# A change to a kernel

A Trainium2 kernel in Tile. Each change is traced through the code before it is run; then its result is given, and at the end why.

## The inputs

The reference program's inputs, by name, type and shape:

~~~text
x: float32 [1, 4096, 512]
ctx_1024: float32 [1, 3202, 512]
itok_BxS2_4_31999: int32 [1, 3202]
ctxb_2048x64: float32 [1, 3202, 64]
L0_xattn_A: float32 [64, 64]
L0_xattn_Bmat: float32 [512, 64]
L0_xattn_Cmat: float32 [64, 512]
L0_xattn_W_in: float32 [512, 512]
L0_xattn_b_in: float32 [512]
L0_xattn_W_qkv: float32 [1536, 512]
L0_xattn_b_qkv: float32 [1536]
L0_xattn_W_o: float32 [512, 512]
L0_xattn_b_o: float32 [512]
L0_xattn_W_prog: float32 [512, 64]
L0_xattn_b_prog: float32 [512]
L0_xattn_g1: float32 [512]
L0_xattn_beta1: float32 [512]
L0_xattn_g2: float32 [512]
L0_xattn_beta2: float32 [512]
~~~

## The kernel

This version passes the check below.

~~~python
from contextlib import ExitStack
import concourse.bass as bass
import concourse.tile as tile
from concourse import mybir
from concourse.masks import make_identity
from concourse._compat import with_exitstack
F32 = mybir.dt.float32
BF16 = mybir.dt.bfloat16
I32 = mybir.dt.int32
AF = mybir.ActivationFunctionType
ALU = mybir.AluOpType
AX = mybir.AxisListType
PSUM = bass.MemoryType.PSUM
DRAM = bass.MemoryType.DRAM
T, S2, H, NH, HD, NS = 4096, 3202, 512, 8, 64, 64
P = 128
NC = H // P
NCH = 26
CK = 124
NDC = NCH // 2
GC = 4
QB = 512
NQB = T // QB
NT = QB // P
QU = QB // 2
LAG = 2
EPS = 1e-5
L = 16
WARM = 8
NCK = T // L // 2
TOL = 2.0**-21
def keys(c):
    return CK if c < GC else CK - 1
def key0(c):
    return c * (CK - 1) + min(c, GC)
@with_exitstack
def xattn_ssm_kernel(
    ctx: ExitStack,
    tc: tile.TileContext,
    x: bass.AP,
    ctx_in: bass.AP,
    ctxb: bass.AP,
    at: bass.AP,
    bmat: bass.AP,
    cmat: bass.AP,
    w_in: bass.AP,
    b_in: bass.AP,
    wqkv_t: bass.AP,
    b_qkv: bass.AP,
    wo_t: bass.AP,
    b_o: bass.AP,
    wprog_t: bass.AP,
    b_prog: bass.AP,
    g1: bass.AP,
    beta1: bass.AP,
    g2: bass.AP,
    beta2: bass.AP,
    out: bass.AP,
):
    nc = tc.nc
    dram = ctx.enter_context(tc.tile_pool(name="dram", bufs=1, space=DRAM))
    x1d = dram.tile([T, H], F32, name="x1d")
    kd = dram.tile([NC, NDC, P, 2 * CK], F32, name="kd")
    vd = dram.tile([NC, NDC, CK, 2, P], F32, name="vd")
    const = ctx.enter_context(tc.tile_pool(name="const", bufs=1))
    u = const.tile([P, L, NCK], F32, name="u")
    ident = const.tile([P, P], F32, name="ident")
    make_identity(nc, ident)
    ones = const.tile([P, HD], F32, name="ones")
    nc.vector.memset(ones, 1.0)
    neg_half = const.tile([P, 1], F32, name="neg_half")
    nc.gpsimd.memset(neg_half, -0.5)
    sel = const.tile([4, 4, P], F32, name="sel")
    nc.vector.tensor_copy(sel, ident[:4, :4].unsqueeze(2).to_broadcast([4, 4, P]))
    g1s = const.tile([P, NC], F32, name="g1s")
    be1s = const.tile([P, NC], F32, name="be1s")
    g2s = const.tile([P, NC], F32, name="g2s")
    be2s = const.tile([P, NC], F32, name="be2s")
    bqkv = const.tile([P, 3 * NC], F32, name="bqkv")
    for t, src in ((g1s, g1), (be1s, beta1), (g2s, g2), (be2s, beta2), (bqkv, b_qkv)):
        nc.sync.dma_start(t, src)
    wc = const.tile([P, NC, NS], F32, name="wc")
    bu = const.tile([P, 1], F32, name="bu")
    rowb = const.tile([P, H], F32, name="rowb")
    modb = const.tile([P, H], F32, name="modb")
    a_t = const.tile([P, P], F32, name="a_t")
    nc.vector.memset(a_t, 0.0)
    actx = ctx.enter_context(ExitStack())
    kv = actx.enter_context(tc.tile_pool(name="kv", bufs=1))
    wq = kv.tile([P, NC, H], F32, name="wq")
    wo = kv.tile([P, NC, H], F32, name="wo")
    ln = actx.enter_context(tc.tile_pool(name="ln", bufs=2))
    def normalize(xt, n, name):
        st = ln.tile([P, nc.vector.BN_STATS_DIM], F32, tag="st", name=f"st_{name}")
        nc.vector.bn_stats(st[:n], xt[:n])
        mv = ln.tile([P, nc.vector.BN_AGGR_DIM], F32, tag="mv", name=f"mv_{name}")
        nc.vector.bn_aggr(mv[:n], st[:n])
        ve = ln.tile([P, 1], F32, tag="ve", name=f"ve_{name}")
        nc.gpsimd.tensor_scalar(ve[:n], mv[:n, 1:2], EPS, None, ALU.add)
        rstd = ln.tile([P, 1], F32, tag="rstd", name=f"rstd_{name}")
        nc.gpsimd.tensor_tensor(rstd[:n], ve[:n], neg_half[:n], ALU.pow)
        nmr = ln.tile([P, 1], F32, tag="nmr", name=f"nmr_{name}")
        nc.gpsimd.tensor_scalar(
            nmr[:n], mv[:n, 0:1], rstd[:n], -1.0, ALU.mult, ALU.mult
        )
        xh = ln.tile([P, H], F32, tag="xh", name=f"xh_{name}")
        nc.scalar.activation(
            xh[:n], xt[:n], AF.Identity, bias=nmr[:n], scale=rstd[:n]
        )
        return xh
    def transposed(pool, tag, dst, xh, n, name, copy):
        tp = pool.tile([P, NC, P], F32, tag=tag, name=f"tp_{name}")
        for c in range(NC):
            nc.tensor.transpose(
                tp[:, c, :n], xh[:n, c * P : (c + 1) * P], ident[:n, :n]
            )
        copy(dst, tp[:, :, :n])
    prep = ExitStack()
    kps = prep.enter_context(tc.tile_pool(name="kps", bufs=2, space=PSUM))
    wp = prep.enter_context(tc.tile_pool(name="wkv", bufs=1))
    cin = prep.enter_context(tc.tile_pool(name="cin", bufs=3))
    ctp = prep.enter_context(tc.tile_pool(name="cT", bufs=2))
    wk = wp.tile([P, NC, H], F32, name="wk")
    wv = wp.tile([P, NC, H], F32, name="wv")
    wsrc = wqkv_t.rearrange("(c p) o -> p c o", p=P)
    nc.scalar.dma_start(wk, wsrc[:, :, H : 2 * H])
    nc.scalar.dma_start(wv, wsrc[:, :, 2 * H : 3 * H])
    nc.scalar.dma_start(wq, wsrc[:, :, 0:H])
    nc.scalar.dma_start(wo, wo_t.rearrange("(c p) o -> p c o", p=P))
    bias = const.tile([P, 3 * NC], F32, name="bias")
    for k, w in ((1, wk), (2, wv), (0, wq)):
        pb = kps.tile([P, 512], F32, tag="t", name=f"pb_{k}")
        for o in range(NC):
            for i in range(NC):
                nc.tensor.matmul(
                    pb[:, o : o + 1],
                    w[:, i, o * P : (o + 1) * P],
                    be1s[:, i : i + 1],
                    start=(i == 0),
                    stop=(i == NC - 1),
                )
        nc.vector.tensor_tensor(
            bias[:, k * NC : (k + 1) * NC],
            pb[:, :NC],
            bqkv[:, k * NC : (k + 1) * NC],
            ALU.add,
        )
        for i in range(NC):
            nc.vector.tensor_scalar(
                w[:, i, :], w[:, i, :], g1s[:, i : i + 1], None, ALU.mult
            )
    nc.vector.tensor_scalar(bias[:, :NC], bias[:, :NC], HD**-0.5, None, ALU.mult)
    for g in range(0, NCH, GC):
        chunks = range(g, min(g + GC, NCH))
        k0 = key0(g)
        n_g = sum(keys(c) for c in chunks)
        ct = ctp.tile([P, NC, GC * CK], F32, tag="ct", name=f"ct_{g}")
        for c in chunks:
            n, o = keys(c), key0(c) - k0
            xt = cin.tile([CK, H], F32, tag="cx", name=f"cx_{c}")
            nc.sync.dma_start(xt[:n], ctx_in[key0(c) : key0(c) + n, :])
            xh = normalize(xt, n, f"c{c}")
            copy = nc.vector.tensor_copy if c % 2 else nc.scalar.copy
            transposed(kps, "t", ct[:, :, o : o + n], xh, n, f"c{c}", copy)
            pv = kps.tile([P, 512], F32, tag="v", name=f"pv_{c}")
            for i in range(NC):
                nc.tensor.matmul(
                    pv[:n, :H],
                    ct[:, i, o : o + n],
                    wv[:, i, :],
                    start=(i == 0),
                    stop=(i == NC - 1),
                )
            vs = cin.tile([CK, NC, P], F32, tag="vs", name=f"vs_{c}")
            nc.scalar.copy(vs[:n], pv[:n, :H])
            nc.sync.dma_start(
                vd[:, c // 2, :n, c % 2, :].rearrange("h p d -> p h d"), vs[:n]
            )
        for hp in range(NC):
            pk = kps.tile([P, 512], F32, tag="k", name=f"pk_{g}_{hp}", bufs=3)
            for i in range(NC):
                nc.tensor.matmul(
                    pk[:, :n_g],
                    wk[:, i, hp * P : (hp + 1) * P],
                    ct[:, i, :n_g],
                    start=(i == 0),
                    stop=(i == NC - 1),
                )
            ks = cin.tile([P, GC * CK], F32, tag="ks", name=f"ks_{g}_{hp}")
            nc.scalar.activation(
                ks[:, :n_g], pk[:, :n_g], AF.Identity, bias=bias[:, NC + hp : NC + hp + 1]
            )
            for c in chunks[::2]:
                n, o = 2 * keys(c), key0(c) - k0
                nc.sync.dma_start(kd[hp, c // 2, :, :n], ks[:, o : o + n])
    prep.close()
    ps_s = actx.enter_context(tc.tile_pool(name="ps_s", bufs=2, space=PSUM))
    ps_b = actx.enter_context(tc.tile_pool(name="ps_b", bufs=1, space=PSUM))
    ps_o = actx.enter_context(tc.tile_pool(name="ps_o", bufs=1, space=PSUM))
    ps_m = actx.enter_context(tc.tile_pool(name="ps_m", bufs=2, space=PSUM))
    with tc.tile_pool(name="prep", bufs=1) as pp:
        for k in (0, NS):
            nc.scalar.dma_start(a_t[k : k + NS, k : k + NS], at)
        win = pp.tile([P, NC, H], F32, name="win")
        nc.scalar.dma_start(win, w_in.rearrange("(c p) i -> p c i", p=P))
        bm = pp.tile([P, NC, NS], F32, name="bm")
        nc.scalar.dma_start(bm, bmat.rearrange("(c p) s -> p c s", p=P))
        bi = pp.tile([P, NC], F32, name="bi")
        nc.scalar.dma_start(bi, b_in)
        pb = ps_o.tile([P, 512], F32, tag="o", name="pb")
        for c in range(NC):
            nc.tensor.matmul(
                pb[:NS, 0:1], bm[:, c, :], bi[:, c : c + 1], start=(c == 0), stop=False
            )
        for i in range(NC):
            pw = ps_m.tile([P, 512], F32, tag="m", name=f"pw_{i}")
            for c in range(NC):
                nc.tensor.matmul(
                    pw[:, :NS],
                    win[:, c, i * P : (i + 1) * P],
                    bm[:, c, :],
                    start=(c == 0),
                    stop=(c == NC - 1),
                )
            nc.vector.tensor_copy(wc[:, i, :], pw[:, :NS])
        for i in range(NC):
            nc.tensor.matmul(
                pb[:NS, 0:1], wc[:, i, :], be2s[:, i : i + 1], start=False, stop=(i == NC - 1)
            )
        for k in (0, NS):
            nc.vector.tensor_copy(bu[k : k + NS], pb[:NS, 0:1])
        for i in range(NC):
            nc.vector.tensor_scalar(
                wc[:, i, :], wc[:, i, :], g2s[:, i : i + 1], None, ALU.mult
            )
        cb = pp.tile([CK, NCH, NS], F32, name="cb")
        a = GC * CK
        nc.scalar.dma_start(
            cb[:, :GC, :], ctxb[:a, :].rearrange("(c p) d -> p c d", p=CK)
        )
        nc.scalar.dma_start(
            cb[: CK - 1, GC:, :], ctxb[a:, :].rearrange("(c p) d -> p c d", p=CK - 1)
        )
        wp_t = pp.tile([NS, H], F32, name="wp_t")
        nc.scalar.dma_start(wp_t, wprog_t)
        bp = pp.tile([1, 2, H], F32, name="bp")
        nc.scalar.dma_start(bp[:, 0, :], b_prog)
        nc.scalar.dma_start(bp[:, 1, :], b_o.rearrange("(a h) -> a h", a=1))
        pm = ps_m.tile([P, 512], F32, tag="m", name="pm")
        for c in range(NCH):
            n = keys(c)
            nc.tensor.matmul(
                pm[:NS, 0:1],
                cb[:n, c, :],
                ones[:n, 0:1],
                start=(c == 0),
                stop=(c == NCH - 1),
            )
        mean = pp.tile([NS, 1], F32, name="mean")
        nc.vector.tensor_scalar(mean, pm[:NS, 0:1], 1.0 / S2, None, ALU.mult)
        ones_row = pp.tile([1, P], F32, name="ones_row")
        nc.vector.memset(ones_row, 1.0)
        def rows(dst, k, name, terms):
            pr = ps_m.tile([P, 512], F32, tag="m", name=f"pr_{name}")
            for i, (left, right) in enumerate(terms):
                nc.tensor.matmul(
                    pr[0:1, :], left, right, start=(i == 0), stop=(i == len(terms) - 1)
                )
            row = pp.tile([1, H], F32, name=f"row_{name}")
            nc.vector.tensor_tensor(row, pr[0:1, :], bp[:, k, :], ALU.add)
            pmod = ps_m.tile([P, 512], F32, tag="m", name=f"pmod_{name}")
            nc.tensor.matmul(pmod, ones_row, row, start=True, stop=True)
            nc.vector.tensor_copy(dst, pmod)
        rows(modb, 0, "mod", [(mean, wp_t)])
        rows(
            rowb,
            1,
            "o",
            [
                (bias[:, 2 * NC + c : 2 * NC + c + 1], wo[:, c, :])
                for c in range(NC)
            ],
        )
    kp = actx.enter_context(tc.tile_pool(name="kp", bufs=NDC + 3))
    sp_ = actx.enter_context(tc.tile_pool(name="sp_", bufs=NDC + LAG + 3))
    xp = actx.enter_context(tc.tile_pool(name="xp", bufs=2))
    xnp = actx.enter_context(tc.tile_pool(name="xnp", bufs=2))
    qp = actx.enter_context(tc.tile_pool(name="qp", bufs=6))
    accp = actx.enter_context(tc.tile_pool(name="accp", bufs=2))
    op = actx.enter_context(tc.tile_pool(name="op", bufs=6))
    small = actx.enter_context(tc.tile_pool(name="small", bufs=2))
    qt, o_t = {}, {}
    def queries(Q):
        xns = []
        for half in range(2):
            xn = xnp.tile([P, NC, QU], F32, tag="xn", name=f"xn_{Q}_{half}")
            xns.append(xn)
            for t in range(NT // 2):
                r = Q * QB + half * QU + t * P
                xt = xp.tile([P, H], F32, tag="x", name=f"x_{r}", bufs=3)
                nc.sync.dma_start(xt, x[r : r + P, :])
                xh = normalize(xt, P, f"x{r}")
                yield
                transposed(
                    ps_m, "m", xn[:, :, t * P : (t + 1) * P], xh, P, f"x{r}", nc.scalar.copy
                )
                yield
        for hp in range(NC):
            pq = ps_m.tile([P, 512], F32, tag="m", name=f"pq_{Q}_{hp}")
            for half in range(2):
                for i in range(NC):
                    nc.tensor.matmul(
                        pq[:, half * QU : (half + 1) * QU],
                        wq[:, i, hp * P : (hp + 1) * P],
                        xns[half][:, i, :],
                        start=(i == 0),
                        stop=(i == NC - 1),
                    )
            t = qp.tile([P, QB], F32, tag="q", name=f"q_{Q}_{hp}")
            nc.scalar.activation(
                t, pq, AF.Identity, bias=bias[:, hp : hp + 1], scale=HD**-0.5
            )
            qt[Q, hp] = t
            yield
    def scores(w, c):
        n, q = keys(2 * c), w["q"]
        s = ps_s.tile([P, 2, 2, QU], F32, tag="s", name=f"s_{w['name']}_{c}")
        for b in range(2):
            for a in range(2):
                r = slice(a * HD, (a + 1) * HD)
                nc.tensor.matmul(
                    s[:n, a, b, :],
                    w["k"][c][r, b * n : (b + 1) * n],
                    q[r],
                    start=True,
                    stop=True,
                )
        t = sp_.tile([CK, 2, 2, QU], F32, tag="s", name=f"p_{w['name']}_{c}")
        w["s"][c] = t
        nc.scalar.copy(t[:n], s[:n])
        if c == 0:
            w["top"] = accp.tile([CK, 2, 2, QU], F32, tag="top", name=f"top_{w['name']}")
            nc.vector.tensor_copy(w["top"][:n], s[:n])
        else:
            nc.vector.tensor_tensor(w["top"][:n], s[:n], w["top"][:n], ALU.max)
    def maximum(w):
        m = small.tile([P, 2, 2], F32, tag="m", name=f"m_{w['name']}")
        for t in range(2):
            tp = ps_m.tile([P, 2, 2, CK], F32, tag="m", name=f"tt_{w['name']}_{t}")
            for a in range(2):
                for b in range(2):
                    nc.tensor.transpose(
                        tp[:, a, b, :],
                        w["top"][:, a, b, t * P : (t + 1) * P],
                        ident[:CK, :CK],
                    )
            nc.vector.tensor_reduce(
                m[:, t, :], tp.rearrange("p a b k -> p a (b k)"), AX.X, ALU.max
            )
        yield
        tm = ps_m.tile([P, 512], F32, tag="m", name=f"tm_{w['name']}")
        nc.tensor.transpose(tm[:4, :P], m.rearrange("p t a -> p (t a)"), ident)
        mt = small.tile([4, P], F32, tag="mt", name=f"mt_{w['name']}")
        nc.scalar.copy(mt, tm[:4, :P])
        mb = ps_b.tile([P, 2, QU], F32, tag="b", name=f"mb_{w['name']}")
        w["mb"] = mb
        for t in range(2):
            for a in range(2):
                nc.tensor.matmul(
                    mb[:CK, a, t * P : (t + 1) * P],
                    sel[:, 2 * t + a, :CK],
                    mt,
                    start=True,
                    stop=True,
                )
    def weights(w, c):
        n, t = keys(2 * c), w["s"][c]
        nc.vector.tensor_tensor(
            t[:n],
            t[:n],
            w["mb"][:n].unsqueeze(2).to_broadcast([n, 2, 2, QU]),
            ALU.subtract,
        )
        w["exp"] = lambda: nc.scalar.activation(t[:n], t[:n], AF.Exp)
        def sums():
            if c == 0:
                w["acc"] = accp.tile(
                    [CK, 2, 2, QU], F32, tag="acc", name=f"acc_{w['name']}"
                )
                nc.gpsimd.tensor_copy(w["acc"][:n], t[:n])
            else:
                nc.gpsimd.tensor_tensor(w["acc"][:n], w["acc"][:n], t[:n], ALU.add)
        w["sums"] = sums
    def product(w, c):
        n, t = keys(2 * c), w["s"].pop(c)
        if c == 0:
            w["po"] = ps_o.tile([P, 2, QU], F32, tag="o", name=f"po_{w['name']}")
        for b in range(2):
            for a in range(2):
                nc.tensor.matmul(
                    w["po"][a * HD : (a + 1) * HD, 0, :],
                    vts[(*w["at"][:2], c)][:n, b, a * HD : (a + 1) * HD],
                    t[:n, a, b, :],
                    start=(c == 0 and b == 0),
                    stop=(c == NDC - 1 and b == 1),
                )
    def finish(w):
        Q, hp, half = w["at"]
        if half == 0:
            o_t[Q, hp] = op.tile([P, QB], F32, tag="o", name=f"o_{Q}_{hp}")
        o = o_t[Q, hp][:, half * QU : (half + 1) * QU]
        nc.scalar.copy(o, w["po"][:, 0, :])
        yield
        yield
        pd = ps_m.tile([P, 512], F32, tag="m", name=f"pd_{w['name']}")
        for b in range(2):
            for a in range(2):
                nc.tensor.matmul(
                    pd[a * HD : (a + 1) * HD, :QU],
                    ones[:CK],
                    w["acc"][:, a, b, :],
                    start=(b == 0),
                    stop=(b == 1),
                )
        rd = op.tile([P, QU], F32, tag="rd", name=f"rd_{w['name']}", bufs=2)
        for t in range(2):
            nc.vector.reciprocal(
                rd[:, t * P : (t + 1) * P], pd[:, t * P : (t + 1) * P]
            )
            yield
        nc.gpsimd.tensor_tensor(o, o, rd, ALU.mult)
        yield
    def project(Q):
        for t in range(NT):
            r = Q * QB + t * P
            xt = xp.tile([P, H], F32, tag="x", name=f"xr_{r}", bufs=3)
            nc.sync.dma_start(xt, x[r : r + P, :])
            nc.gpsimd.tensor_tensor(xt, xt, rowb, ALU.add)
            yield
            pa = ps_m.tile([P, H], F32, tag="m", name=f"pa_{r}")
            for c in range(NC):
                nc.tensor.matmul(
                    pa,
                    o_t[Q, c][:, t * P : (t + 1) * P],
                    wo[:, c, :],
                    start=(c == 0),
                    stop=(c == NC - 1),
                )
            x1 = xp.tile([P, H], F32, tag="x1", name=f"x1_{r}")
            nc.vector.tensor_tensor(x1, pa, xt, ALU.add)
            yield
            nc.gpsimd.tensor_tensor(xt, x1, modb, ALU.add)
            nc.sync.dma_start(x1d[r : r + P, :], xt)
            xh = normalize(x1, P, f"y{r}")
            yield
            xn = xp.tile([P, NC, P], F32, tag="xn2", name=f"xn2_{r}", bufs=1)
            transposed(ps_m, "m", xn, xh, P, f"y{r}", nc.scalar.copy)
            yield
            half, c0 = divmod(r // L, NCK)
            hs = slice(half * NS, (half + 1) * NS)
            pu = ps_m.tile([P, P], F32, tag="m", name=f"pu_{r}")
            for c in range(NC):
                nc.tensor.matmul(
                    pu[hs], wc[:, c, :], xn[:, c, :], start=(c == 0), stop=(c == NC - 1)
                )
            nc.vector.tensor_scalar(
                u[hs, :, c0 : c0 + P // L].rearrange("s j c -> s c j"),
                pu[hs].rearrange("s (c j) -> s c j", j=L),
                bu[hs],
                None,
                ALU.add,
            )
            yield
    units = [(Q, hp, half) for Q in range(NQB) for hp in range(NC) for half in range(2)]
    steps = [(i, c) for i in range(len(units)) for c in range(NDC)]
    ws, first, rest = {}, [], []
    def step():
        for g in (first, rest):
            if g:
                if next(g[0], "end") == "end":
                    g.pop(0)
                return
    for _ in queries(0):
        pass
    kts, vts = {}, {}
    def load_k(i, c):
        Q, hp, half = units[i]
        if half == 0:
            t = kp.tile([P, 2 * CK], F32, tag="k", name=f"k_{Q}_{hp}_{c}")
            n = 2 * keys(2 * c)
            nc.sync.dma_start(t[:, :n], kd[hp, c, :, :n])
            kts[Q, hp, c] = t
    def load_v(i, c):
        Q, hp, half = units[i]
        if half == 0:
            t = kp.tile([CK, 2, P], F32, tag="v", name=f"v_{Q}_{hp}_{c}")
            n = keys(2 * c)
            nc.sync.dma_start(t[:n], vd[hp, c, :n])
            vts[Q, hp, c] = t
    AHEAD = 2
    for g in range(AHEAD):
        load_k(*steps[g])
    for g in range(len(steps) + NDC + LAG + 1):
        if g + AHEAD < len(steps):
            load_k(*steps[g + AHEAD])
        if g < len(steps):
            i, c = steps[g]
            Q, hp, half = units[i]
            if c == 0:
                ws[i] = dict(
                    name=f"{Q}_{hp}_{half}", at=units[i], s={}, k={},
                    q=qt[Q, hp][:, half * QU : (half + 1) * QU],
                )
                if (hp, half) == (1, 0) and Q + 1 < NQB:
                    rest.append(queries(Q + 1))
            ws[i]["k"][c] = kts[Q, hp, c]
        b = g - NDC - LAG
        if 0 <= b + AHEAD < len(steps):
            load_v(*steps[b + AHEAD])
        if 0 <= b < len(steps):
            weights(ws[steps[b][0]], steps[b][1])
        if g < len(steps):
            scores(ws[i], c)
        if 0 <= b < len(steps):
            ws[steps[b][0]]["exp"]()
            ws[steps[b][0]]["sums"]()
        if 0 <= b - 1 < len(steps):
            j, d = steps[b - 1]
            product(ws[j], d)
            if d == NDC - 1:
                first.append(finish(ws[j]))
                if units[j][1:] == (NC - 1, 1):
                    rest.insert(0, project(units[j][0]))
        for back, start in ((1, True), (2, False)):
            if 0 <= g - back < len(steps) and steps[g - back][1] == NDC - 1:
                j = steps[g - back][0]
                if start:
                    ws[j]["max"] = maximum(ws[j])
                next(ws[j]["max"], None)
        step()
    while first or rest:
        step()
    actx.close()
    sp = ctx.enter_context(tc.tile_pool(name="sp", bufs=1))
    c2 = sp.tile([P, H], F32, name="c2")
    for k in (0, NS):
        nc.sync.dma_start(c2[k : k + NS], cmat)
    a_half = sp.tile([P, P], F32, name="a_half")
    nc.vector.tensor_scalar(a_half, a_t, 0.5, None, ALU.mult)
    c_half = sp.tile([P, H], F32, name="c_half")
    nc.vector.tensor_scalar(c_half, c2, 0.5, None, ALU.mult)
    thp = ctx.enter_context(tc.tile_pool(name="thp", bufs=2))
    yp = ctx.enter_context(tc.tile_pool(name="yp", bufs=3))
    ps_z = ctx.enter_context(tc.tile_pool(name="ps_z", bufs=5, space=PSUM))
    ps_y = ctx.enter_context(tc.tile_pool(name="ps_y", bufs=3, space=PSUM))
    us = sp.tile([P, NCK], F32, name="us")
    nc.vector.memset(us[:, 0:1], 0.0)
    nc.vector.tensor_copy(us[:, 1:], u[:, L - 1, : NCK - 1])
    nc.vector.tensor_copy(us[NS:, 0:1], u[:NS, L - 1, NCK - 1 :])
    he = [sp.tile([P, NCK], F32, name=f"he{i}") for i in range(2)]
    h = sp.tile([P, L, NCK], F32, name="h")
    ok = sp.tile([P, NCK], F32, name="ok")
    def move(dst, t):
        nc.vector.tensor_copy(dst[:, 1:], t[:, : NCK - 1])
        nc.vector.tensor_copy(dst[NS:, 0:1], t[:NS, NCK - 1 :])
    def sweep(first, start, name, each=None):
        banks = {}
        for j in range(first, L):
            q = j // 4
            if q not in banks:
                z = ps_z.tile([P, 4, NCK], F32, tag="z", name=f"z_{name}_{q}")
                if q:
                    nc.tensor.matmul(
                        z, a_t, u[:, 4 * q - 1 : 4 * q + 3, :], start=True, stop=True
                    )
                else:
                    nc.tensor.matmul(z[:, 0, :], a_t, us, start=True, stop=True)
                    nc.tensor.matmul(
                        z[:, 1:, :], a_t, u[:, :3, :], start=False, stop=True,
                        skip_group_check=True,
                    )
                banks[q] = z
            zj = banks[q][:, j % 4, :]
            before = h[:, j - 1, :] if j > first else start
            if before is not None:
                nc.tensor.matmul(
                    zj, a_half, before, start=False, stop=True, skip_group_check=True
                )
            th = thp.tile([P, NCK], F32, tag="th", name=f"th_{name}_{j}")
            nc.scalar.activation(th, zj, AF.Tanh, scale=0.5)
            nc.vector.scalar_tensor_tensor(h[:, j, :], th, 1.0, zj, ALU.add, ALU.mult)
            if each is not None:
                each(j)
    x1r = x1d.rearrange("(v c j) o -> v j c o", v=2, j=L)
    outr = out.rearrange("(v c j) o -> v j c o", v=2, j=L)
    def output(j, name):
        for v in range(2):
            s = slice(v * NS, (v + 1) * NS)
            xr = yp.tile([P, H], F32, tag=f"xr{v}", name=f"xr_{name}_{j}_{v}")
            nc.sync.dma_start(xr, x1r[v, j])
            py = ps_y.tile([P, H], F32, tag="y", name=f"py_{name}_{j}_{v}")
            nc.tensor.matmul(py, h[s, j, :], c_half[s], start=True, stop=False)
            nc.tensor.matmul(py, u[s, j, :], c2[s], start=False, stop=True)
            y = yp.tile([P, H], F32, tag=f"y{v}", name=f"y_{name}_{j}_{v}")
            nc.vector.tensor_tensor(y, py, xr, ALU.add)
            nc.scalar.dma_start(outr[v, j], y)
    for t in he:
        nc.vector.memset(t[:, 0:1], 0.0)
    sweep(L - WARM, None, "a")
    move(he[0], h[:, L - 1, :])
    sweep(0, he[0], "b")
    move(he[1], h[:, L - 1, :])
    sweep(0, he[1], "c", each=lambda j: output(j, "c"))
    top = sp.tile([P, 1], F32, name="top")
    nc.vector.tensor_reduce(
        top, h[:, L - 1, :], AX.X, ALU.max, apply_absolute_value=True
    )
    nc.vector.tensor_scalar(top, top, TOL, None, ALU.mult)
    df = sp.tile([P, NCK], F32, name="df")
    move(he[0], h[:, L - 1, :])
    nc.vector.tensor_tensor(df, he[0], he[1], ALU.subtract)
    nc.vector.tensor_scalar(ok, df, top, None, ALU.is_le)
    nc.vector.tensor_scalar(df, df, -1.0, None, ALU.mult)
    nc.vector.tensor_scalar(df, df, top, None, ALU.is_le)
    nc.vector.tensor_tensor(ok, ok, df, ALU.mult)
    bad = sp.tile([P, 1], F32, name="bad")
    nc.vector.tensor_reduce(bad, ok, AX.X, ALU.add, negate=True)
    nc.vector.tensor_scalar(bad, bad, float(NCK), None, ALU.add)
    pbad = ps_y.tile([P, H], F32, tag="y", name="pbad")
    nc.tensor.matmul(pbad[0:1, 0:1], bad, ones[:, 0:1], start=True, stop=True)
    nbad = sp.tile([1, 1], I32, name="nbad")
    nc.vector.tensor_copy(nbad, pbad[0:1, 0:1])
    n = nc.values_load(nbad[0:1, 0:1], min_val=0, max_val=P * NCK)
    with tc.If(n > 0):
        with tc.For_i(0, 2 * NCK, 1):
            sweep(0, he[0], "r")
            move(he[0], h[:, L - 1, :])
        for j in range(L):
            output(j, "r")
def _columns(a):
    return a.reshape(-1, P).T
_L = "L0_xattn_"
_INS = [
    ("x", lambda a: a[0]),
    ("ctx_1024", lambda a: a[0]),
    ("ctxb_2048x64", lambda a: a[0]),
    (_L + "A", lambda a: a.T),
    (_L + "Bmat", None),
    (_L + "Cmat", None),
    (_L + "W_in", None),
    (_L + "b_in", _columns),
    (_L + "W_qkv", lambda a: a.T),
    (_L + "b_qkv", _columns),
    (_L + "W_o", lambda a: a.T),
    (_L + "b_o", None),
    (_L + "W_prog", lambda a: a.T),
    (_L + "b_prog", lambda a: a.reshape(1, -1)),
    (_L + "g1", _columns),
    (_L + "beta1", _columns),
    (_L + "g2", _columns),
    (_L + "beta2", _columns),
]
def kernel(**inputs):
    import numpy as _np
    import concourse.bacc as _bacc
    import concourse.tile as _tile
    from concourse import mybir as _mybir
    from concourse.bass_utils import run_bass_kernel_spmd as _run
    nc = _bacc.Bacc("TRN2", target_bir_lowering=False, num_devices=1)
    arrays, args = {}, []
    for name, lay in _INS:
        a = _np.asarray(inputs[name])
        a = _np.ascontiguousarray(lay(a) if lay else a)
        arrays[f"in_{name}_dram"] = a
        args.append(
            nc.dram_tensor(
                f"in_{name}_dram", a.shape, _mybir.dt.from_np(a.dtype), kind="ExternalInput"
            ).ap()
        )
    args.append(nc.dram_tensor("out_dram", (T, H), F32, kind="ExternalOutput").ap())
    with _tile.TileContext(nc) as tc:
        xattn_ssm_kernel(tc, *args)
    r = _run(nc, [arrays], core_ids=[0])
    return r.results[0]["out_dram"].reshape(1, T, H)
~~~

## The check

Each version is built for the chip and then run in the instruction-level simulator with its race detector on. The run must end, and the outputs must be finite and agree with the reference within bounds. A version can fail by a data race, a semaphore race, a deadlock, NaN or inf, wrong values, a read of memory that it has not written, or a refusal by the build. The simulator fills memory that was never written with NaN and refuses most reads of bytes that still belong to an earlier tile. Tile gives a tile its slot at its first write; tiles of one tag take their slots in the order in which the code first writes them, while other ready work may be reordered; a deadlock over slots is found when the kernel is built.

## Change 1, to the kernel above

~~~diff
--- before.py
+++ after.py
@@ -70,8 +70,6 @@
     nc.vector.memset(ones, 1.0)
     neg_half = const.tile([P, 1], F32, name="neg_half")
     nc.gpsimd.memset(neg_half, -0.5)
-    sel = const.tile([4, 4, P], F32, name="sel")
-    nc.vector.tensor_copy(sel, ident[:4, :4].unsqueeze(2).to_broadcast([4, 4, P]))
     g1s = const.tile([P, NC], F32, name="g1s")
     be1s = const.tile([P, NC], F32, name="be1s")
     g2s = const.tile([P, NC], F32, name="g2s")
@@ -90,7 +88,7 @@
     wq = kv.tile([P, NC, H], F32, name="wq")
     wo = kv.tile([P, NC, H], F32, name="wo")
     ln = actx.enter_context(tc.tile_pool(name="ln", bufs=2))
-    def normalize(xt, n, name):
+    def normalize(xt, n, name, later=False):
         st = ln.tile([P, nc.vector.BN_STATS_DIM], F32, tag="st", name=f"st_{name}")
         nc.vector.bn_stats(st[:n], xt[:n])
         mv = ln.tile([P, nc.vector.BN_AGGR_DIM], F32, tag="mv", name=f"mv_{name}")
@@ -103,11 +101,13 @@
         nc.gpsimd.tensor_scalar(
             nmr[:n], mv[:n, 0:1], rstd[:n], -1.0, ALU.mult, ALU.mult
         )
-        xh = ln.tile([P, H], F32, tag="xh", name=f"xh_{name}")
-        nc.scalar.activation(
-            xh[:n], xt[:n], AF.Identity, bias=nmr[:n], scale=rstd[:n]
-        )
-        return xh
+        def scaled():
+            xh = ln.tile([P, H], F32, tag="xh", name=f"xh_{name}")
+            nc.scalar.activation(
+                xh[:n], xt[:n], AF.Identity, bias=nmr[:n], scale=rstd[:n]
+            )
+            return xh
+        return scaled if later else scaled()
     def transposed(pool, tag, dst, xh, n, name, copy):
         tp = pool.tile([P, NC, P], F32, tag=tag, name=f"tp_{name}")
         for c in range(NC):
@@ -281,7 +281,7 @@
                 for c in range(NC)
             ],
         )
-    kp = actx.enter_context(tc.tile_pool(name="kp", bufs=NDC + 3))
+    kp = actx.enter_context(tc.tile_pool(name="kp", bufs=NDC + 4))
     sp_ = actx.enter_context(tc.tile_pool(name="sp_", bufs=NDC + LAG + 3))
     xp = actx.enter_context(tc.tile_pool(name="xp", bufs=2))
     xnp = actx.enter_context(tc.tile_pool(name="xnp", bufs=2))
@@ -299,7 +299,10 @@
                 r = Q * QB + half * QU + t * P
                 xt = xp.tile([P, H], F32, tag="x", name=f"x_{r}", bufs=3)
                 nc.sync.dma_start(xt, x[r : r + P, :])
-                xh = normalize(xt, P, f"x{r}")
+                yield
+                scaled = normalize(xt, P, f"x{r}", later=True)
+                yield
+                xh = scaled()
                 yield
                 transposed(
                     ps_m, "m", xn[:, :, t * P : (t + 1) * P], xh, P, f"x{r}", nc.scalar.copy
@@ -330,14 +333,17 @@
                 r = slice(a * HD, (a + 1) * HD)
                 nc.tensor.matmul(
                     s[:n, a, b, :],
-                    w["k"][c][r, b * n : (b + 1) * n],
+                    kts[(*w["at"][:2], c)][r, b * n : (b + 1) * n],
                     q[r],
                     start=True,
                     stop=True,
                 )
         t = sp_.tile([CK, 2, 2, QU], F32, tag="s", name=f"p_{w['name']}_{c}")
         w["s"][c] = t
+        w["ps"] = s
         nc.scalar.copy(t[:n], s[:n])
+    def running(w, c):
+        n, s = keys(2 * c), w["ps"]
         if c == 0:
             w["top"] = accp.tile([CK, 2, 2, QU], F32, tag="top", name=f"top_{w['name']}")
             nc.vector.tensor_copy(w["top"][:n], s[:n])
@@ -345,8 +351,10 @@
             nc.vector.tensor_tensor(w["top"][:n], s[:n], w["top"][:n], ALU.max)
     def maximum(w):
         m = small.tile([P, 2, 2], F32, tag="m", name=f"m_{w['name']}")
+        tps = []
         for t in range(2):
             tp = ps_m.tile([P, 2, 2, CK], F32, tag="m", name=f"tt_{w['name']}_{t}")
+            tps.append(tp)
             for a in range(2):
                 for b in range(2):
                     nc.tensor.transpose(
@@ -354,26 +362,22 @@
                         w["top"][:, a, b, t * P : (t + 1) * P],
                         ident[:CK, :CK],
                     )
+        yield
+        for t in range(2):
             nc.vector.tensor_reduce(
-                m[:, t, :], tp.rearrange("p a b k -> p a (b k)"), AX.X, ALU.max
+                m[:, t, :], tps[t].rearrange("p a b k -> p a (b k)"), AX.X, ALU.max
             )
         yield
-        tm = ps_m.tile([P, 512], F32, tag="m", name=f"tm_{w['name']}")
-        nc.tensor.transpose(tm[:4, :P], m.rearrange("p t a -> p (t a)"), ident)
-        mt = small.tile([4, P], F32, tag="mt", name=f"mt_{w['name']}")
-        nc.scalar.copy(mt, tm[:4, :P])
         mb = ps_b.tile([P, 2, QU], F32, tag="b", name=f"mb_{w['name']}")
         w["mb"] = mb
         for t in range(2):
             for a in range(2):
-                nc.tensor.matmul(
+                nc.tensor.transpose(
                     mb[:CK, a, t * P : (t + 1) * P],
-                    sel[:, 2 * t + a, :CK],
-                    mt,
-                    start=True,
-                    stop=True,
-                )
-    def weights(w, c):
+                    m[:, t, a : a + 1].to_broadcast([P, CK]),
+                    ident,
+                )
+    def subtract(w, c):
         n, t = keys(2 * c), w["s"][c]
         nc.vector.tensor_tensor(
             t[:n],
@@ -381,16 +385,14 @@
             w["mb"][:n].unsqueeze(2).to_broadcast([n, 2, 2, QU]),
             ALU.subtract,
         )
-        w["exp"] = lambda: nc.scalar.activation(t[:n], t[:n], AF.Exp)
-        def sums():
-            if c == 0:
-                w["acc"] = accp.tile(
-                    [CK, 2, 2, QU], F32, tag="acc", name=f"acc_{w['name']}"
-                )
-                nc.gpsimd.tensor_copy(w["acc"][:n], t[:n])
-            else:
-                nc.gpsimd.tensor_tensor(w["acc"][:n], w["acc"][:n], t[:n], ALU.add)
-        w["sums"] = sums
+    def weights(w, c):
+        n, t = keys(2 * c), w["s"][c]
+        nc.scalar.activation(t[:n], t[:n], AF.Exp)
+        if c == 0:
+            w["acc"] = accp.tile([CK, 2, 2, QU], F32, tag="acc", name=f"acc_{w['name']}")
+            nc.gpsimd.tensor_copy(w["acc"][:n], t[:n])
+        else:
+            nc.gpsimd.tensor_tensor(w["acc"][:n], w["acc"][:n], t[:n], ALU.add)
     def product(w, c):
         n, t = keys(2 * c), w["s"].pop(c)
         if c == 0:
@@ -413,28 +415,36 @@
         yield
         yield
         pd = ps_m.tile([P, 512], F32, tag="m", name=f"pd_{w['name']}")
-        for b in range(2):
+        for t in range(2):
             for a in range(2):
-                nc.tensor.matmul(
-                    pd[a * HD : (a + 1) * HD, :QU],
-                    ones[:CK],
-                    w["acc"][:, a, b, :],
-                    start=(b == 0),
-                    stop=(b == 1),
-                )
-        rd = op.tile([P, QU], F32, tag="rd", name=f"rd_{w['name']}", bufs=2)
+                for b in range(2):
+                    nc.tensor.matmul(
+                        pd[:, 2 * t + a : 2 * t + a + 1],
+                        w["acc"][:, a, b, t * P : (t + 1) * P],
+                        ones[:CK, 0:1],
+                        start=(b == 0),
+                        stop=(b == 1),
+                    )
+        rd = small.tile([P, 2, 2], F32, tag="rd", name=f"rd_{w['name']}")
+        nc.vector.reciprocal(rd.rearrange("p t a -> p (t a)"), pd[:, :4])
+        wide = op.tile([P, 2, 2, HD], F32, tag="rd", name=f"wide_{w['name']}", bufs=2)
+        nc.scalar.copy(wide, rd.unsqueeze(3).to_broadcast([P, 2, 2, HD]))
+        yield
+        rb = ps_m.tile([P, 512], F32, tag="m", name=f"rb_{w['name']}")
         for t in range(2):
-            nc.vector.reciprocal(
-                rd[:, t * P : (t + 1) * P], pd[:, t * P : (t + 1) * P]
-            )
-            yield
-        nc.gpsimd.tensor_tensor(o, o, rd, ALU.mult)
+            nc.tensor.transpose(
+                rb[:, t * P : (t + 1) * P],
+                wide[:, t].rearrange("p a d -> p (a d)"),
+                ident,
+            )
+        nc.vector.tensor_tensor(o, o, rb[:, :QU], ALU.mult)
         yield
     def project(Q):
         for t in range(NT):
             r = Q * QB + t * P
             xt = xp.tile([P, H], F32, tag="x", name=f"xr_{r}", bufs=3)
             nc.sync.dma_start(xt, x[r : r + P, :])
+            yield
             nc.gpsimd.tensor_tensor(xt, xt, rowb, ALU.add)
             yield
             pa = ps_m.tile([P, H], F32, tag="m", name=f"pa_{r}")
@@ -448,11 +458,12 @@
                 )
             x1 = xp.tile([P, H], F32, tag="x1", name=f"x1_{r}")
             nc.vector.tensor_tensor(x1, pa, xt, ALU.add)
+            scaled = normalize(x1, P, f"y{r}", later=True)
+            nc.gpsimd.tensor_tensor(xt, x1, modb, ALU.add)
             yield
-            nc.gpsimd.tensor_tensor(xt, x1, modb, ALU.add)
+            xh = scaled()
+            yield
             nc.sync.dma_start(x1d[r : r + P, :], xt)
-            xh = normalize(x1, P, f"y{r}")
-            yield
             xn = xp.tile([P, NC, P], F32, tag="xn2", name=f"xn2_{r}", bufs=1)
             transposed(ps_m, "m", xn, xh, P, f"y{r}", nc.scalar.copy)
             yield
@@ -471,17 +482,6 @@
                 ALU.add,
             )
             yield
-    units = [(Q, hp, half) for Q in range(NQB) for hp in range(NC) for half in range(2)]
-    steps = [(i, c) for i in range(len(units)) for c in range(NDC)]
-    ws, first, rest = {}, [], []
-    def step():
-        for g in (first, rest):
-            if g:
-                if next(g[0], "end") == "end":
-                    g.pop(0)
-                return
-    for _ in queries(0):
-        pass
     kts, vts = {}, {}
     def load_k(i, c):
         Q, hp, half = units[i]
@@ -497,49 +497,63 @@
             n = keys(2 * c)
             nc.sync.dma_start(t[:n], vd[hp, c, :n])
             vts[Q, hp, c] = t
-    AHEAD = 2
-    for g in range(AHEAD):
-        load_k(*steps[g])
-    for g in range(len(steps) + NDC + LAG + 1):
-        if g + AHEAD < len(steps):
-            load_k(*steps[g + AHEAD])
-        if g < len(steps):
-            i, c = steps[g]
-            Q, hp, half = units[i]
-            if c == 0:
-                ws[i] = dict(
-                    name=f"{Q}_{hp}_{half}", at=units[i], s={}, k={},
-                    q=qt[Q, hp][:, half * QU : (half + 1) * QU],
-                )
-                if (hp, half) == (1, 0) and Q + 1 < NQB:
-                    rest.append(queries(Q + 1))
-            ws[i]["k"][c] = kts[Q, hp, c]
-        b = g - NDC - LAG
-        if 0 <= b + AHEAD < len(steps):
-            load_v(*steps[b + AHEAD])
-        if 0 <= b < len(steps):
-            weights(ws[steps[b][0]], steps[b][1])
-        if g < len(steps):
-            scores(ws[i], c)
-        if 0 <= b < len(steps):
-            ws[steps[b][0]]["exp"]()
-            ws[steps[b][0]]["sums"]()
-        if 0 <= b - 1 < len(steps):
-            j, d = steps[b - 1]
-            product(ws[j], d)
-            if d == NDC - 1:
-                first.append(finish(ws[j]))
-                if units[j][1:] == (NC - 1, 1):
-                    rest.insert(0, project(units[j][0]))
-        for back, start in ((1, True), (2, False)):
-            if 0 <= g - back < len(steps) and steps[g - back][1] == NDC - 1:
-                j = steps[g - back][0]
-                if start:
-                    ws[j]["max"] = maximum(ws[j])
-                next(ws[j]["max"], None)
-        step()
-    while first or rest:
-        step()
+    units = [(Q, hp, half) for Q in range(NQB) for hp in range(NC) for half in range(2)]
+    steps = [(i, c) for i in range(len(units)) for c in range(NDC)]
+    AHEAD = 3
+    ws, first, rest = {}, [], []
+    def at(k):
+        if 0 <= k < len(steps):
+            return ws[steps[k][0]], steps[k][1]
+    def background():
+        for g in (first, rest):
+            if g and next(g[0], "end") == "end":
+                g.pop(0)
+    for _ in queries(0):
+        pass
+    with tc.manual_schedule():
+        for g in range(AHEAD):
+            load_k(*steps[g])
+        for g in range(len(steps) + NDC + LAG + 1):
+            b = g - NDC - LAG
+            if g + AHEAD < len(steps):
+                load_k(*steps[g + AHEAD])
+            if 0 <= b + AHEAD < len(steps):
+                load_v(*steps[b + AHEAD])
+            if g < len(steps):
+                i, c = steps[g]
+                Q, hp, half = units[i]
+                if c == 0:
+                    ws[i] = dict(
+                        name=f"{Q}_{hp}_{half}", at=units[i], s={},
+                        q=qt[Q, hp][:, half * QU : (half + 1) * QU],
+                    )
+                    if (hp, half) == (0, 1) and Q + 1 < NQB:
+                        rest.append(queries(Q + 1))
+            now, prev, sub, mul = at(g), at(g - 1), at(b), at(b - 1)
+            if prev:
+                running(*prev)
+            if now:
+                scores(*now)
+            ends = {k: at(g - k)[0] for k in (1, 2, 3) if at(g - k) and at(g - k)[1] == NDC - 1}
+            if 3 in ends:
+                next(ends[3]["max"], None)
+            if sub:
+                subtract(*sub)
+                weights(*sub)
+            if 2 in ends:
+                next(ends[2]["max"])
+            if mul:
+                product(*mul)
+                if mul[1] == NDC - 1:
+                    first.append(finish(mul[0]))
+                    if mul[0]["at"][1:] == (NC - 1, 1):
+                        rest.insert(0, project(mul[0]["at"][0]))
+            background()
+            if 1 in ends:
+                ends[1]["max"] = maximum(ends[1])
+                next(ends[1]["max"])
+        while first or rest:
+            background()
     actx.close()
     sp = ctx.enter_context(tc.tile_pool(name="sp", bufs=1))
     c2 = sp.tile([P, H], F32, name="c2")
~~~

### Trace

1. Hunks in order.
 - `sel` (const, 2048 B) goes.
 - `normalize` gains `later=True`, which defers the `xh` activation into `scaled()`.
 - `kp` goes from 16 to 17 slots per tag (`k` 992 B, `v` 1024 B).
 - `queries` goes from two to four segments per 128 rows.
 - `scores` reads `kts` directly and stores `w["ps"]`; the running max moves to `running`.
 - `maximum` becomes three segments, holds two `ps_m` tiles over one yield, and fills `mb` by transposing a broadcast column; `mt` goes.
 - `weights` splits into `subtract` and `weights`.
 - `finish` takes sums into `pd[:, :4]`, then `rd` (tag in `small`), `wide`, `rb`.
 - `project` gets six segments per row tile.
 - The main loop is rewritten inside `tc.manual_schedule()` with `AHEAD = 3`; `background()` advances both `first` and `rest` each trip; `queries(Q + 1)` is appended at `(hp, half) == (0, 1)`.

2. Space. Growth is 2016 B from `kp` and 32 B of `rd` data; the losses are 2048 B of `sel` and 1024 B of `mt`. `wide` has the 1024 B per slot of the old `rd`. Nothing grows overall. PSUM: `ps_s` 4 banks, `ps_b` 1, `ps_o` 1, `ps_m` 2, which makes 8.

3. New operands. `m[:, t, a : a + 1].to_broadcast([P, CK])` is a [128, 124] data operand with step 0; with `ident` it gives [124, 128], so `mb[k, a, t*128+q] = m[q, t, a]`, the value that the `sel` matmul gave. The Trainium skill's page on TensorE gives a transpose as `in.T @ identity`. `pd[:, 2t+a]` is `acc` [124, 128] against `ones[:CK, 0:1]`. Each b pair closes before the next `start`, so the bank-wide clear of `has_written` bits touches no open sum and, by the PSUM page, no data. `wide[:, t]` transposed has row `a*64+d`, the row order of `o`. The final multiply runs on VectorE, which may read `rb` in PSUM; GpSimd could not. These close on shape and value.

4. Is `top` complete when it is transposed? The last score of unit 0 is at g=12. At g=13 `running(*prev)` handles c=12, and `maximum` starts at the end of that trip. At g=14 the reduces run, at g=15 `mb` is written, and then `subtract` takes b=15-15=0. Unit 1's `mb` comes at g=28; unit 0's last subtract is at g=27. The order closes with one `mb` slot. Row 123 of `top` and `acc` is written at c=0, where n=124. The three `next` calls match two yields and the end, the third having a default.

5. `w["ps"]`: `running(*prev)` precedes `scores(*now)`, so c's tile is read before the name is replaced; `s` has 2 slots and tile g needs g-2, whose last reader is at g-1. This closes.

6. Slots of `sp_`: a tile lives from `scores` at g to `product` at g+16, so 17 are live against 18. `k`: chunk c of a pair is loaded at 26p+c-3 and last read at 26p+13+c; the next pair's chunk c comes at 26p+23+c, so at most 13 are live, plus a small margin. `v` lives about one trip more. Both close with 17.

7. `ps_m`: the two `tt` tiles are opened after `background()` at g=13 and reduced at g=14 before that trip's `background()`. Does any generator hold an `m` tile over a yield? `pq`, `pa`, `pu`, `pd`, `rb` and the `tp` tiles are each read in the segment that writes them. This closes.

8. `po` has one slot: unit 0's last product is at g=28, where `finish` is appended and its copy runs in the same trip; the next `po` starts at g=29. `finish` needs five calls of 13 available. `project(Q)` reads `pa` for t=0 on its third call, from half 0 columns, finished 13 trips before; half 1 columns are read from t=2 on. This closes.

9. `queries(Q+1)` for Q≥1 is suspended after two calls when `project` is inserted before it, holding one `x`, one `rstd` and one `nmr`. `project` needs one more of each at a time, with 3, 2 and 2 slots. With slots taken from a free pool this works.

10. `qp` has `bufs=6` and the diff leaves it. How many `q` tiles are live? `queries(0)` makes four before the loop. `queries(1)` is appended at g=13 (unit 1, c=0) and now advances every trip, with no `project` ahead of it. Calls 1 to 16 are the 4×4 row-tile segments, g=13 to 28. Calls 17 to 20 are the `pq` segments: hp=0 at g=29, hp=1 at 30, hp=2 at 31, hp=3 at 32.

11. Releases: `q_0_0` is last read by scores at g=25; `q_0_1` serves units 2 and 3, g=26 to 51. At g=29 and 30 the fifth and sixth slots go; at g=31 `q_1_2` takes `q_0_0`'s. At g=32 `q_1_3` needs a seventh: live are `q_0_1`, `q_0_2`, `q_0_3`, `q_1_0`, `q_1_1`, `q_1_2`. The earliest release is `q_0_1` after the scores of g=51, which the code issues 19 trips later.

12. Can those scores run first? The write of `q_1_3` is `nc.scalar.activation(t, pq, AF.Identity, ...)` on ScalarE. In code order the `nc.scalar.copy(t[:n], s[:n])` of g=33 stands behind it. With two `s` slots, the scores of g=35 need the copy of g=33. So TensorE cannot get to g=51 while ScalarE waits for it: a cycle, if `manual_schedule` keeps the code's order per engine. The Trainium skill's PSUM page calls ScalarE's queue strict FIFO. What `manual_schedule` does is not printed; its name and the hand-ordered loop suggest a fixed order. A scheduler free to reorder could place the later copies before that activation.

13. Was this met before the change? The old loop appended at g=26, `finish` took precedence in `step()`, and the twelfth segment came near g=49, still before g=51; there the scheduler could let the ready scores go first. For Q≥1 in the new code `project` takes 25 calls from offset 15, so hp=3 falls at offset 57, after 51. Only the first block meets the shortage.

14. Weighing: values, operands, space and the other slots close. The `q_1_3` slot at g=32 waits on scores of g=51 that its own engine must feed. The forecast is a deadlock over slots, most likely found at the build; the doubt is whether the manual schedule really fixes the order.

Verdict before the run: it deadlocks (chance of passing: 27 in 100).

### Result

The version deadlocked.

~~~text
DeadlockException: Deadlock detected!
Tile q_1_3_2084 (needed by I-2085, InstActivation from kernel.py::323) is waiting for a slot of tag 'q' of pool 'qp' (bufs=6); all of that tag's slots are held by q_0_1_1415, q_0_2_1426, q_0_3_1437, q_1_0_1983, q_1_1_2024, q_1_2_2056.
Tile v_0_1_9_2359 (needed by I-2360, InstDMACopy from kernel.py::498) is waiting for a slot of tag 'v' of pool 'kp' (bufs=17); all of that tag's slots are held by v_0_0_10_1773, v_0_0_11_1802, v_0_0_12_1823, v_0_0_5_1665, v_0_0_6_1684, v_0_0_7_1711, v_0_0_8_1730, v_0_0_9_1753, v_0_1_0_2167, v_0_1_1_2184, v_0_1_2_2212, v_0_1_3_2232, v_0_1_4_2256, v_0_1_5_2274, v_0_1_6_2304, v_0_1_7_2325, v_0_1_8_2342.
If the tiles on a line above must be live at the same time, raise bufs= for their tag or give some of them another tag.
  line 695, in kernel: with _tile.TileContext(nc) as tc:
~~~

## Trying a fix

Steps 10 to 12 found this: q_1_3 is the seventh q tile for bufs=6, with exactly the six holders printed. The v_0_1_9 line follows from that stall. Starting queries(Q + 1) at unit (1, 1) puts the request after q_0_1's last scores at g=51, without more SBUF.

~~~diff
--- before.py
+++ after.py
@@ -528,5 +528,5 @@
                         q=qt[Q, hp][:, half * QU : (half + 1) * QU],
                     )
-                    if (hp, half) == (0, 1) and Q + 1 < NQB:
+                    if (hp, half) == (1, 1) and Q + 1 < NQB:
                         rest.append(queries(Q + 1))
             now, prev, sub, mul = at(g), at(g - 1), at(b), at(b - 1)
~~~

For the first block, calls start at g=39, so the four q tiles are written at g=55 to 58, after g=51. In later blocks project's 25 calls fill offsets 15 to 39; queries then writes q at offsets 56 to 59, before offset 104, and is never suspended holding an x tile. Space is unchanged. The remaining risk is a value or race fault that the build failure hid. Chance of passing: 85 in 100.

The patched version passed the check.

The run confirms the patch for the check; the patched version was not run on a chip. It cures the fault: `q_1_3` is asked for only after `q_0_1`'s last scores, with the pool unchanged. It gives up the start at g=13, so `queries(1)` begins 26 trips later; the rest of the change stays. `bufs=7` for `qp` would be another place, not run.

## Why change 1 failed

A generator that a hand-ordered loop advances asks for its slots in code order. Where `manual_schedule` keeps each engine in code order, the tile that frees a slot must have its last read earlier in that order, or that read must at least not depend on work that stands behind the waiting instruction on that instruction's engine. Here the activation that wants the slot stands on ScalarE ahead of the copies that later scores need.

That the manual schedule keeps ScalarE in code order is not stated by the message. It is read from the `v` slots still held there: the product at g=34 freed nothing, because step 18's exp, at g=33, sits behind the activation.

Before the change the wait existed too, near g=49. That the scheduler then let the ready scores go first is a reading, not run.

On a chip. The build stops while the instructions are being ordered, so no program exists and nothing reaches a chip.

The trace in hindsight. The forecast was right. Steps 10 to 12 decided it: the segment count, the seventh `q` tile at g=32 and the ScalarE cycle. The trips and the cycle are counted from the code and fit the message.

Step 8 is false in a detail: "half 0 columns, finished 13 trips before". Half 0's multiply is in the fourth `finish` call, 12 trips before that `pa`. The order still holds.

Step 12 rested on the unprinted `manual_schedule`. The result supports a fixed order on ScalarE. Step 13's account of reordering in the passing kernel stays a reading. Its count of Q≥1 at offset 57 recounts correctly. The message's `v` line is no second fault against step 6, which counted trips in code order, and the patched version passed with 17 slots.

To carry over. When a hand-ordered loop starts a background generator earlier or advances it faster, count the trip of each of its tile writes against the last read that frees the slot. If that read depends on later work of the same in-order engine, the wait is a cycle.
